# MLP pass of the fused GNN kernel: per-edge sum of node term and gathered source row moved from VectorE to TensorE accumulation in PSUM

A Trainium2 kernel in raw Bass, reviewed for correctness before it was run.

## The reference

~~~python
import numpy as np
import jax
import jax.numpy as jnp
def _softmax(x, axis=-1):
    return jax.nn.softmax(x, axis=axis)
def _gelu(x):
    return jax.nn.gelu(x, approximate=True)
def _silu(x):
    return jax.nn.silu(x)
def _sigmoid(x):
    return jax.nn.sigmoid(x)
def _layernorm(x, axis=-1, eps=1e-05):
    m = jnp.mean(x, axis=axis, keepdims=True)
    v = jnp.var(x, axis=axis, keepdims=True)
    return (x - m) / jnp.sqrt(v + eps)
def _scatter_add(tgt, idx, src, axis=0):
    return tgt.at[idx].add(src)
def _segment_sum(src, seg, n):
    return jax.ops.segment_sum(src, seg, n)
kernel_name = 'mk_gnn_preln_d4_gnn_r8_73004a'
def setup_inputs(seed: int=0):
    np.random.seed(seed)
    _w = jnp.asarray
    def _rec_inputs():
        import jax
        import jax.numpy as jnp
        _gk = jax.random.key(seed)
        x = -8.776e-05 + 1 * jax.random.normal(jax.random.fold_in(_gk, 1), (5000, 128), jnp.float32)
        _s = jax.random.randint(jax.random.fold_in(_gk, 2), (40000,), 0, 5000, jnp.int32)
        _d = jax.random.randint(jax.random.fold_in(_gk, 3), (40000,), 0, 5000, jnp.int32)
        _loop = jnp.arange(5000, dtype=jnp.int32)
        src = jnp.concatenate([_s, _d, _loop])
        dst = jnp.concatenate([_d, _s, _loop])
        _o = jnp.argsort(dst, stable=True)
        src = src[_o]
        dst = dst[_o]
        return (x, src, dst)
    x, src, dst = _rec_inputs()
    def _L0_gnn_setup():
        import jax, jax.numpy as jnp
        import numpy as np
        N = 5000
        E = 80000
        F_IN = 128
        F_OUT = 128
        EPS = 1e-06
        key = jax.random.key(seed)
        k1, k2, k3, k4, k5 = jax.random.split(key, 5)
        x = jax.random.normal(k1, (N, F_IN), dtype=jnp.float32)
        row = jax.random.randint(k2, (E,), 0, N, dtype=jnp.int32)
        col = jax.random.randint(k3, (E,), 0, N, dtype=jnp.int32)
        W = jax.random.normal(k4, (F_OUT, F_IN), dtype=jnp.float32) * (1.0 / np.sqrt(F_IN))
        b = jax.random.normal(k5, (F_OUT,), dtype=jnp.float32) * 0.01
        return {'x': x, 'row': row, 'col': col, 'W': W, 'b': b}
    _L0_gnn_all = _L0_gnn_setup()
    _L0_gnn_in = {k: v for k, v in _L0_gnn_all.items() if k in ('W', 'b')}
    del _L0_gnn_all
    def _L1_gnn_setup():
        import jax, jax.numpy as jnp
        import numpy as np
        N_NODES = 6250
        N_EDGES = 100000
        D = 128
        key = jax.random.key(seed)
        ks = jax.random.split(key, 6)
        feat = jax.random.normal(ks[0], (N_NODES, D), dtype=jnp.float32)
        src = jax.random.randint(ks[1], (N_EDGES,), 0, N_NODES)
        dst = jax.random.randint(ks[2], (N_EDGES,), 0, N_NODES)
        W_edge = jax.random.normal(ks[3], (D, 2 * D), dtype=jnp.float32) * (1.0 / np.sqrt(2 * D))
        W_node = jax.random.normal(ks[4], (D, D), dtype=jnp.float32) * (1.0 / np.sqrt(D))
        b_node = jax.random.normal(ks[5], (D,), dtype=jnp.float32) * 0.01
        return {'feat': feat, 'src': src, 'dst': dst, 'W_edge': W_edge, 'W_node': W_node, 'b_node': b_node}
    _L1_gnn_all = _L1_gnn_setup()
    _L1_gnn_in = {k: v for k, v in _L1_gnn_all.items() if k in ('W_edge', 'W_node', 'b_node')}
    del _L1_gnn_all
    def _L2_gnn_setup():
        import jax, jax.numpy as jnp
        import numpy as np
        N_NODES = 6250
        HEADS = 16
        HEAD_DIM = 8
        IN_DIM = 128
        HID = HEADS * HEAD_DIM
        NEG_SLOPE = 0.2
        def _gat_conv(x, src, dst, W, a_src, a_dst, bias):
            N = x.shape[0]
            xh = (x @ W).reshape(N, HEADS, HEAD_DIM)
            al_s = jnp.einsum('nhc,hc->nh', xh, a_src)
            al_d = jnp.einsum('nhc,hc->nh', xh, a_dst)
            e = jax.nn.leaky_relu(al_s[src] + al_d[dst], NEG_SLOPE)
            m = jax.ops.segment_max(e, dst, num_segments=N)
            m = jnp.where(jnp.isfinite(m), m, 0.0)
            ex = jnp.exp(e - m[dst])
            denom = jax.ops.segment_sum(ex, dst, num_segments=N)
            alpha = ex / (denom[dst] + 1e-16)
            msg = xh[src] * alpha[:, :, None]
            out = jax.ops.segment_sum(msg, dst, num_segments=N)
            return out.reshape(N, HID) + bias
        key = jax.random.key(seed)
        ks = jax.random.split(key, 12)
        s = 1.0 / np.sqrt(IN_DIM)
        s2 = 1.0 / np.sqrt(HID)
        return {'x': jax.random.normal(ks[0], (N_NODES, IN_DIM), jnp.float32), 'edge_index': jax.random.randint(ks[1], (2, 100000), 0, N_NODES, jnp.int64), 'W1': jax.random.normal(ks[2], (IN_DIM, HID), jnp.float32) * s, 'a_src1': jax.random.normal(ks[3], (HEADS, HEAD_DIM), jnp.float32) * s, 'a_dst1': jax.random.normal(ks[4], (HEADS, HEAD_DIM), jnp.float32) * s, 'b1': jnp.zeros((HID,), jnp.float32), 'W2': jax.random.normal(ks[5], (HID, HID), jnp.float32) * s2, 'a_src2': jax.random.normal(ks[6], (HEADS, HEAD_DIM), jnp.float32) * s2, 'a_dst2': jax.random.normal(ks[7], (HEADS, HEAD_DIM), jnp.float32) * s2, 'b2': jnp.zeros((HID,), jnp.float32)}
    _L2_gnn_all = _L2_gnn_setup()
    _L2_gnn_in = {k: v for k, v in _L2_gnn_all.items() if k in ('W1', 'a_src1', 'a_dst1', 'b1', 'W2', 'a_src2', 'a_dst2', 'b2')}
    del _L2_gnn_all
    def _L3_gnn_setup():
        import jax, jax.numpy as jnp
        import numpy as np
        N = 6250
        E = 100000
        D_IN = 128
        HEADS = 2
        C = 64
        key = jax.random.key(seed)
        ks = jax.random.split(key, 10)
        scale = 1.0 / np.sqrt(D_IN)
        x = jax.random.normal(ks[0], (N, D_IN), dtype=jnp.float32)
        edge_index = jax.random.randint(ks[1], (2, E), 0, N, dtype=jnp.int64)
        Wq = jax.random.normal(ks[2], (D_IN, HEADS * C), dtype=jnp.float32) * scale
        Wk = jax.random.normal(ks[3], (D_IN, HEADS * C), dtype=jnp.float32) * scale
        Wv = jax.random.normal(ks[4], (D_IN, HEADS * C), dtype=jnp.float32) * scale
        Wskip = jax.random.normal(ks[5], (D_IN, HEADS * C), dtype=jnp.float32) * scale
        bq = jnp.zeros((HEADS * C,), dtype=jnp.float32)
        bk = jnp.zeros((HEADS * C,), dtype=jnp.float32)
        bv = jnp.zeros((HEADS * C,), dtype=jnp.float32)
        bskip = jnp.zeros((HEADS * C,), dtype=jnp.float32)
        return {'x': x, 'edge_index': edge_index, 'Wq': Wq, 'bq': bq, 'Wk': Wk, 'bk': bk, 'Wv': Wv, 'bv': bv, 'Wskip': Wskip, 'bskip': bskip}
    _L3_gnn_all = _L3_gnn_setup()
    _L3_gnn_in = {k: v for k, v in _L3_gnn_all.items() if k in ('Wq', 'bq', 'Wk', 'bk', 'Wv', 'bv', 'Wskip', 'bskip')}
    del _L3_gnn_all
    return {'x': x, 'src': src, 'dst': dst, 'L0_gnn_W': _L0_gnn_in['W'], 'L0_gnn_b': _L0_gnn_in['b'], 'L1_gnn_W_edge': _L1_gnn_in['W_edge'], 'L1_gnn_W_node': _L1_gnn_in['W_node'], 'L1_gnn_b_node': _L1_gnn_in['b_node'], 'L2_gnn_W1': _L2_gnn_in['W1'], 'L2_gnn_a_src1': _L2_gnn_in['a_src1'], 'L2_gnn_a_dst1': _L2_gnn_in['a_dst1'], 'L2_gnn_b1': _L2_gnn_in['b1'], 'L2_gnn_W2': _L2_gnn_in['W2'], 'L2_gnn_a_src2': _L2_gnn_in['a_src2'], 'L2_gnn_a_dst2': _L2_gnn_in['a_dst2'], 'L2_gnn_b2': _L2_gnn_in['b2'], 'L3_gnn_Wq': _L3_gnn_in['Wq'], 'L3_gnn_bq': _L3_gnn_in['bq'], 'L3_gnn_Wk': _L3_gnn_in['Wk'], 'L3_gnn_bk': _L3_gnn_in['bk'], 'L3_gnn_Wv': _L3_gnn_in['Wv'], 'L3_gnn_bv': _L3_gnn_in['bv'], 'L3_gnn_Wskip': _L3_gnn_in['Wskip'], 'L3_gnn_bskip': _L3_gnn_in['bskip']}
def reference(x, src, dst, L0_gnn_W, L0_gnn_b, L1_gnn_W_edge, L1_gnn_W_node, L1_gnn_b_node, L2_gnn_W1, L2_gnn_a_src1, L2_gnn_a_dst1, L2_gnn_b1, L2_gnn_W2, L2_gnn_a_src2, L2_gnn_a_dst2, L2_gnn_b2, L3_gnn_Wq, L3_gnn_bq, L3_gnn_Wk, L3_gnn_bk, L3_gnn_Wv, L3_gnn_bv, L3_gnn_Wskip, L3_gnn_bskip):
    import jax
    import jax.numpy as jnp
    def _L0_gnn_ref(x, row, col, W, b):
        import jax, jax.numpy as jnp
        import numpy as np
        N = 5000
        E = 80000
        F_IN = 128
        F_OUT = 128
        EPS = 1e-06
        neigh_sum = jax.ops.segment_sum(x[col], row, num_segments=N)
        deg = jax.ops.segment_sum(jnp.ones((row.shape[0],), x.dtype), row, num_segments=N)
        neighbor_mean = neigh_sum / (deg[:, None] + EPS)
        return neighbor_mean @ W.T + b
    def _L1_gnn_ref(feat, src, dst, W_edge, W_node, b_node):
        import jax, jax.numpy as jnp
        import numpy as np
        N_NODES = 6250
        N_EDGES = 100000
        D = 128
        N = feat.shape[0]
        eh = jnp.concatenate([feat[src], feat[dst]], axis=1) @ W_edge.T
        eh = jax.nn.relu(eh)
        s = jax.ops.segment_sum(eh, dst, num_segments=N)
        cnt = jax.ops.segment_sum(jnp.ones((dst.shape[0],), feat.dtype), dst, num_segments=N)[:, None]
        h = jnp.where(cnt > 0, s / jnp.maximum(cnt, 1.0), 0.0)
        return jax.nn.relu(h @ W_node.T + b_node)
    def _L2_gnn_ref(x, edge_index, W1, a_src1, a_dst1, b1, W2, a_src2, a_dst2, b2):
        import jax, jax.numpy as jnp
        import numpy as np
        N_NODES = 6250
        HEADS = 16
        HEAD_DIM = 8
        IN_DIM = 128
        HID = HEADS * HEAD_DIM
        NEG_SLOPE = 0.2
        def _gat_conv(x, src, dst, W, a_src, a_dst, bias):
            N = x.shape[0]
            xh = (x @ W).reshape(N, HEADS, HEAD_DIM)
            al_s = jnp.einsum('nhc,hc->nh', xh, a_src)
            al_d = jnp.einsum('nhc,hc->nh', xh, a_dst)
            e = jax.nn.leaky_relu(al_s[src] + al_d[dst], NEG_SLOPE)
            m = jax.ops.segment_max(e, dst, num_segments=N)
            m = jnp.where(jnp.isfinite(m), m, 0.0)
            ex = jnp.exp(e - m[dst])
            denom = jax.ops.segment_sum(ex, dst, num_segments=N)
            alpha = ex / (denom[dst] + 1e-16)
            msg = xh[src] * alpha[:, :, None]
            out = jax.ops.segment_sum(msg, dst, num_segments=N)
            return out.reshape(N, HID) + bias
        N = x.shape[0]
        loops = jnp.arange(N, dtype=edge_index.dtype)
        src = jnp.concatenate([edge_index[0], loops])
        dst = jnp.concatenate([edge_index[1], loops])
        h = jax.nn.elu(_gat_conv(x, src, dst, W1, a_src1, a_dst1, b1))
        h = _gat_conv(h, src, dst, W2, a_src2, a_dst2, b2)
        return h
    def _L3_gnn_ref(x, edge_index, Wq, bq, Wk, bk, Wv, bv, Wskip, bskip):
        import jax, jax.numpy as jnp
        import numpy as np
        N = 6250
        E = 100000
        D_IN = 128
        HEADS = 2
        C = 64
        n = x.shape[0]
        src, dst = (edge_index[0], edge_index[1])
        q = (x @ Wq + bq).reshape(n, HEADS, C)
        k = (x @ Wk + bk).reshape(n, HEADS, C)
        v = (x @ Wv + bv).reshape(n, HEADS, C)
        alpha = (q[dst] * k[src]).sum(-1) * (1.0 / np.sqrt(C)).astype(np.float32)
        m = jax.ops.segment_max(alpha, dst, num_segments=n)
        a = jnp.exp(alpha - m[dst])
        denom = jax.ops.segment_sum(a, dst, num_segments=n)
        agg = jax.ops.segment_sum(a[:, :, None] * v[src], dst, num_segments=n)
        agg = agg / jnp.maximum(denom, 1e-16)[:, :, None]
        out = agg.reshape(n, HEADS * C) + (x @ Wskip + bskip)
        return out
    edge_index = jnp.stack([src, dst])
    h = jnp.maximum(_layernorm(x, axis=-1), 0.0)
    x = x + _L0_gnn_ref(h, src, dst, L0_gnn_W, L0_gnn_b)
    h = jnp.maximum(_layernorm(x, axis=-1), 0.0)
    x = x + _L1_gnn_ref(h, src, dst, L1_gnn_W_edge, L1_gnn_W_node, L1_gnn_b_node)
    h = jnp.maximum(_layernorm(x, axis=-1), 0.0)
    x = x + _L2_gnn_ref(h, edge_index, L2_gnn_W1, L2_gnn_a_src1, L2_gnn_a_dst1, L2_gnn_b1, L2_gnn_W2, L2_gnn_a_src2, L2_gnn_a_dst2, L2_gnn_b2)
    h = jnp.maximum(_layernorm(x, axis=-1), 0.0)
    x = x + _L3_gnn_ref(h, edge_index, L3_gnn_Wq, L3_gnn_bq, L3_gnn_Wk, L3_gnn_bk, L3_gnn_Wv, L3_gnn_bv, L3_gnn_Wskip, L3_gnn_bskip)
    return x
_drawn_inputs = setup_inputs
def setup_inputs(seed=0):
    import zlib
    import numpy as np
    out = dict(_drawn_inputs(seed))
    spreads = {'L2_gnn_b1': (0.0, 0.1),
     'L2_gnn_b2': (0.0, 0.1),
     'L3_gnn_bq': (0.0, 0.8),
     'L3_gnn_bk': (0.0, 2.0),
     'L3_gnn_bv': (0.0, 0.1),
     'L3_gnn_bskip': (0.0, 0.1)}
    factors = {'L0_gnn_b': 5.805,
     'L1_gnn_b_node': 7.231,
     'L2_gnn_a_src1': 4.073,
     'L2_gnn_a_dst1': 32.59,
     'L2_gnn_a_src2': 45.053,
     'L2_gnn_a_dst2': 171.363}
    for name, (base, spread) in spreads.items():
        noise = np.random.default_rng([zlib.crc32(name.encode()), seed]).standard_normal(out[name].shape)
        drawn = base * np.exp(spread * noise) if base else spread * noise
        out[name] = jnp.asarray(drawn.astype(out[name].dtype))
    for name, factor in factors.items():
        out[name] = (out[name] * factor).astype(out[name].dtype)
    return out
~~~

## The kernel before

This version passed the check below.

Parts that the change does not touch are left out, as marked.

~~~python
from contextlib import ExitStack
import concourse.bass as bass
from concourse import mybir
F32 = mybir.dt.float32
BF16 = mybir.dt.bfloat16
I32 = mybir.dt.int32
ALU = mybir.AluOpType
ACT = mybir.ActivationFunctionType
AX = mybir.AxisListType
P = 128
G = 8
RING = 4
H = 2
SLOTS = 8
BIG = 1.0e30
LN_EPS = 1e-5
MEAN_EPS = 1e-6
SOFTMAX_EPS = 1e-16
class Count:
    def __init__(self, sem, per=1, by=1):
        self.sem, self.per, self.by, self.base = sem, per, by, 0
    def __call__(self, r, k=None):
        return self.sem, (r * self.per + (self.per if k is None else k + 1)) * self.by + self.base
    def close(self, rounds):
        self.base += rounds * self.per * self.by
class Place:
    def __init__(self, i, k, g, n):
        self.i, self.k, self.g, self.n = i, k, g, n
        self.q = k % 2
    def plus(self, d):
        at = self.k + d
        return Place(self.i + at // RING, at % RING, self.g + d, self.n)
    def has(self, d):
        return not isinstance(self.g, int) or 0 <= self.g + d < self.n
def sweep(eng, n, turn, early=0, late=0, tail=0):
    head = -(-late // RING) if late else 1
    last = (n - max(early, tail)) // RING
# ... lines 38 to 44 left out
def program(nc, x, src, dst, w0, b0, w_edge, w_node, b_node, w1, as1, ad1, b1, w2, as2, ad2, b2,
            wq, bq, wk, bk, wv, bv, wskip, bskip, out):
    N, D = x.shape
    E = src.shape[0]
    T = -(-E // P)
    NB = -(-N // P)
    NP = NB * P
    STEPS = T + NB - 1
    NG = -(-STEPS // G)
    SC = -(-(NG * G) // P)
    SP_ = SC * P
    NT = -(-T // G)
    FULL, REST = N // P, N % P
    UNITS = NB // H
    HEADS1, HEADS3 = as1.shape[0], 2
    Q_SCALE = float(D // HEADS3) ** -0.5
    DH = D + HEADS1
    PLACES, STRIDE, BANK = 9, 170, 512
    assert D == P and NB % G == 0 and REST and NG * G == STEPS and NG % RING == 0
    assert NT % RING == 0 and T % G == 1 and NT + RING <= NG
    first_drams = {h: nc.dram_tensor(f"first_dram{h}", [SP_ * h, P], F32, kind="Internal").ap()
                   for h in (HEADS1, HEADS3)}
    dst_pad = nc.dram_tensor("dst_pad", [(T + 1) * P], I32, kind="Internal").ap()
    src_pad = nc.dram_tensor("src_pad", [(T + 1) * P], I32, kind="Internal").ap()
    hot_drams = [nc.dram_tensor(name, [NG * P, G * P], BF16, kind="Internal").ap() for name in ("onehots", "onehots_turned")]
    block_dram = nc.dram_tensor("block_dram", [SP_], I32, kind="Internal").ap()
    src_steps = nc.dram_tensor("src_steps", [P, SP_], I32, kind="Internal").ap()
    tables = [nc.dram_tensor(f"table{i}", [NP, w], F32, kind="Internal").ap()
              for i, w in enumerate((D, D, D + HEADS1, D + HEADS1, 2 * D))]
    ctx = ExitStack()
    with ctx:
        def sb(name, shape, dt=F32):
            return ctx.enter_context(nc.sbuf_tensor(name, shape, dt))
        def sem(name):
            return ctx.enter_context(nc.semaphore(name))
        X = sb("X", [P, NB, D])
# ... lines 81 to 102 left out
        GT = flatG.rearrange("p (r g w) -> p r g w", r=RING, g=G)
# ... lines 104 to 112 left out
        O = sb("O", [P, 2, G, P])
# ... lines 114 to 116 left out
        V = sb("V", [P, 2, G, DH])
# ... lines 118 to 135 left out
        psT = ctx.enter_context(nc.psum_tensor("psT", [P, G, P], BF16))
        psDS = ctx.enter_context(nc.psum_tensor("psDS", [P, 3 * BANK], F32))
        psD = psDS[:, 0:2 * BANK].rearrange("p (g e) -> p g e", g=G)
        psS = psDS[:, 2 * BANK:3 * BANK]
        psA = ctx.enter_context(nc.psum_tensor("psA", [P, G, 256], F32))
# ... lines 141 to 148 left out
        def heads(ap, h):
            return ap.rearrange("p g (h c) -> p g h c", h=h)
        def at_block(t, b, w):
            return t[:, bass.ds(b, 1), 0:w].rearrange("p o w -> p (o w)")
        apart_sem = sem("apart")
        def apart(eng):
            eng.sem_inc(apart_sem, 1)
        reg_sets = {}
        def loaded(eng, which, table, g, n, most, of=None, for_waits=False):
            if (eng.engine, which) not in reg_sets:
                reg_sets[eng.engine, which] = [eng.alloc_register(f"{which}_{j}") for j in range(n)]
# ... lines 160 to 220 left out
        WHOLE, MORE, LEFT = E // P // P, E // P % P, E % P
# ... lines 222 to 224 left out
        WG = [wbuf[:, 1, 0:D + 2 * HEADS1], wbuf[:, 1, 2 * D:3 * D + 2 * HEADS1]]
        WX = wbuf[:, 2, :]
        e_rows = dst_pad.rearrange("(t e) -> t e", e=P)
        s_rows = src_pad.rearrange("(t e) -> t e", e=P)
        with nc.Block() as block:
# ... lines 230 to 259 left out
            def _(eng):
# ... lines 261 to 266 left out
                eng.memset(X[:, FULL, :], 0.0).then_inc(c_sem, 1)
                eng.memset(ident[:, :], 0.0).then_inc(c_sem, 1)
                eng.memset(hmask[:, :], 1.0).then_inc(c_sem, 1)
                for k, value in enumerate((0.0, 1.0, -BIG, LN_EPS)):
# ... lines 271 to 284 left out
            def _(eng):
                eng.wait_ge(c_sem, 15)
                eng.tensor_copy(iota, iota_i).then_inc(c_sem, 1)
                eng.tensor_copy(identb[:, :], ident[:, :]).then_inc(c_sem, 1)
                eng.memset(zerob[:, :], 0.0).then_inc(c_sem, 1)
                eng.memset(newM[:, :, :], -BIG).then_inc(c_sem, 1)
# ... lines 291 to 305 left out
        TILES, FRESH = 1, 2
        TILE_SRC, SRC, SLOTS_, LAST = 1, 2, 3, 4
# ... lines 308 to 311 left out
        with nc.Block() as block:
# ... lines 313 to 406 left out
            def _(eng):
# ... lines 408 to 410 left out
                eng.dma_start(block_dram.rearrange("(c p) -> p c", p=P), tb_i[:, 1, :],
                              allow_slow_non_contiguous=True).then_inc(block_stored, 16)
                eng.wait_ge(block_stored, 16)
                eng.dma_start(blk[:, :], block_dram.rearrange("(a s) -> a s", a=1)).then_inc(block_loaded, 16)
                eng.wait_ge(prepared, marks["src out"])
                eng.dma_start(src_steps.rearrange("p (c s) -> p c s", c=SC), tile_rows).then_inc(first_stored, 16)
# ... lines 417 to 562 left out
        def copy_turned(eng, n, after, c):
            eng.wait_ge(*after(n.u))
            eng.copy(n.YT, n.turned).then_inc(c.sem, 1)
        def close(counts, rounds):
            for c in counts:
                c.close(rounds)
# ... lines 569 to 593 left out
        FIRST = (T - 1) // G
# ... lines 595 to 612 left out
        class SumToMlp:
            home, last, per_turn = in_sum_pass, 7, 8
            counts = (made, xnew, *norm_counts, flip2, lhs2, made2, kept, noted_rows)
            def __init__(self, table):
                self.table = table
            def vector(self, eng, unit):
                if n := unit(1):
                    complete(eng, counted, n.u)
# ... lines 621 to 634 left out
                if n := unit(7):
                    eng.wait_ge(*kept(n.u))
                    eng.tensor_copy(n.at(nodeQ), n.ps[:, :, D:2 * D]).then_inc(noted_rows.sem, 1)
            def scalar(self, eng, unit):
                if n := unit(7):
# ... lines 640 to 646 left out
                if n := unit(2):
                    norm_root(eng, n)
            def tensor(self, eng, unit):
                if n := unit(6):
                    eng.wait_ge(*lhs2(n.u))
# ... lines 652 to 667 left out
        class MlpToGat:
            home, last, per_turn = in_mlp_pass, 7, 8
            counts = (made, biased, xnew, *norm_counts, flip2, lhs2, made2, kept)
            def __init__(self, table):
                self.table = table
            def vector(self, eng, unit):
                if n := unit(1):
                    own_shares(eng, n, 1.0, ALU.max)
# ... lines 676 to 691 left out
            def scalar(self, eng, unit):
# ... lines 693 to 698 left out
                if n := unit(2):
                    norm_root(eng, n)
            def tensor(self, eng, unit):
                if n := unit(6):
                    eng.wait_ge(*lhs2(n.u))
# ... lines 704 to 713 left out
            def over(self):
                close(self.counts, UNITS)
                close((own, shared), NB // G)
                rows_stored.close(2 * UNITS)
        def begin_units(eng, phase, of, p, half):
            if half or not isinstance(p.g, int) or not NG - RING <= p.g < NG:
                return
# ... lines 721 to 742 left out
        FIRST_LATE = (NG - 2) * G - (T - 1)
# ... lines 744 to 751 left out
        def shares_early_2(eng):
            s, m, own_s, w = (t[:, early_blocks, :] for t in (shares, nodeM, nodeS, sums_of_weights))
            eng.wait_ge(*early(0, 2))
            eng.wait_ge(*early_exp(0, 0))
            eng.wait_ge(*added(NG - 3))
            eng.tensor_tensor(s.unsqueeze(3), w, m.unsqueeze(3), ALU.mult).then_inc(early.sem, 1)
            eng.wait_ge(*early(0, 3))
# ... lines 759 to 807 left out
        LATE_TICK = 6
# ... lines 809 to 816 left out
        class GatToGat:
# ... lines 818 to 825 left out
            def vector_2(self, eng):
                pass
            def vector(self, eng):
                eng.wait_ge(*added(NG - 1))
                for t, unit in enumerate(units(8)):
                    if t == LATE_TICK:
# ... lines 832 to 843 left out
            def gpsimd(self, eng):
                shares_early_2(eng)
                shares_early_4(eng)
                for u in range(UNITS):
                    n = Unit(u)
                    shares_known(eng, u)
                    eng.wait_ge(*sums(NG - 1))
                    slot_free(eng, n, lhs2)
                    weighed_self(eng, n)
            def scalar(self, eng):
                shares_exp(eng)
                for unit in units(8):
                    if n := unit(8):
                        gat_rows(eng, n)
                    if n := unit(3):
                        eng.wait_ge(*flip2(n.u))
                        eng.activation(n.Y2, n.turned, ACT.Relu, bias=acol[:, 5:6], scale=-1.0).then_inc(raised.sem, 1)
                        eng.wait_ge(*raised(n.u))
                        eng.activation(n.Y2, n.Y2, ACT.Exp, scale=-1.0).then_inc(powered.sem, 1)
            def tensor(self, eng):
                for unit in units(8):
                    if n := unit(6):
# ... lines 866 to 882 left out
        class GatToDot:
# ... lines 884 to 891 left out
            def vector_2(self, eng):
                pass
            def vector(self, eng):
                eng.wait_ge(*added(NG - 1))
                for t, unit in enumerate(units(9, in_two_banks)):
                    if t == LATE_TICK:
# ... lines 898 to 916 left out
            def gpsimd(self, eng):
# ... lines 918 to 920 left out
                for u in range(UNITS):
                    n = Unit(u)
                    shares_known(eng, u)
                    eng.wait_ge(*sums(NG - 1))
                    slot_free(eng, n, biased)
                    weighed_self(eng, n)
                    eng.wait_ge(*own_row(u))
                    eng.tensor_tensor(n.at(X), n.at(X), n.Y2, ALU.add).then_inc(biased.sem, 1)
            def scalar(self, eng):
                shares_exp(eng)
                for unit in units(9, in_two_banks):
                    if n := unit(8):
                        eng.wait_ge(*made3(n.u))
                        eng.activation(n.at(nodeQ), n.front[:, :, 0:D], ACT.Copy, scale=Q_SCALE).then_inc(lowered.sem, 1)
                    if n := unit(5):
                        eng.wait_ge(*flip2(n.u))
# ... lines 937 to 939 left out
                    if n := unit(1):
                        norm_root(eng, n)
            def tensor(self, eng):
                for unit in units(9, in_two_banks):
                    if n := unit(7):
# ... lines 945 to 967 left out
        class DotToOut:
            counts = (own, denom, mean, xnew)
            EARLY = 4
# ... lines 971 to 978 left out
            def vector_2(self, eng):
                eng.wait_ge(*added(NG - 2))
                for u in range(self.EARLY):
                    self.unit(eng, u)
            def vector(self, eng):
                eng.wait_ge(*added(NG - 1))
                for u in range(self.EARLY, UNITS):
                    self.unit(eng, u)
# ... lines 987 to 992 left out
            def scalar(self, eng):
                pass
            def tensor(self, eng):
                pass
            def sync(self, eng):
# ... lines 998 to 1005 left out
            def over(self):
                close(self.counts, UNITS)
        def fetch_groups(eng, n, table, release):
            tables_stored(eng)
            def turn(p):
                eng.wait_ge(*release(p.g - RING))
                eng.wait_ge(*index(p.g))
                apart(eng)
                for j in range(G):
                    eng.indirect_dma_start(
                        out=GT[:, p.k, j, 0:table.shape[1]], out_offset=None, in_=table,
                        in_offset=bass.IndirectOffsetOnAxis(ap=srcI[:, p.k, j:j + 1], axis=0),
                    ).then_inc(ring_tiles[p.k].sem, 16)
            sweep(eng, n, turn)
        def fetch_tiles(eng, table, over):
            tables_stored(eng)
            to = by_tiles(table.shape[1])[1]
            def has_landed(n):
                eng.wait_ge(*ring_tiles[n % RING](n // RING, min(G, T - n * G) - 1))
                eng.sem_inc(landed.sem, 1)
            for n in range(NT):
                k = n % RING
                if n >= RING:
                    eng.wait_ge(*over(loaded(eng, "over", tiles_over, n - RING, 1, NG - 1, for_waits=True)[0]))
                    apart(eng)
                for t in range(n * G, min(n * G + G, T)):
                    eng.indirect_dma_start(
                        out=to[:, t % (RING * G), :], out_offset=None, in_=table,
                        in_offset=bass.IndirectOffsetOnAxis(ap=srcT[:, t:t + 1], axis=0),
                    ).then_inc(ring_tiles[k].sem, 16)
                    if t % G == G // 2 and n:
                        has_landed(n - 1)
            if T % G <= G // 2:
                has_landed(NT - 2)
            has_landed(NT - 1)
        def landed_steps(eng, p, of):
            ring = by_tiles(D)[1]
            last = isinstance(p.g, int) and p.g == NG - 1
            at = loaded(eng, "slots", slots_of_steps, p.g, G, RING * G - 1)
            need = loaded(eng, "need", tiles_needed, p.g, 2, NT - 1, for_waits=True)
            parts = [(0, G // 2, need[0]), (G // 2, G, need[1])]
            if last:
                parts = [(0, G - 1, loaded(eng, "needed_last", tiles_needed, 2 * NG, 1, NT - 1, for_waits=True)[0]), (G - 1, G, NT - 1)]
            for a, z, group in parts:
                eng.wait_ge(*landed(group))
                for j in range(a, z):
                    ins = of(j, ring[:, bass.ds(at[j], 1), :].rearrange("p o w -> p (o w)"))
            return ins
        def tiles_closed():
            landed.close(NT)
            for k in range(RING):
                ring_tiles[k].base += 16 * len([t for t in range(T) if t // G % RING == k])
        def copy_index(eng, p):
            if not (isinstance(p.i, int) and p.i <= 0):
                eng.wait_ge(*ring_tiles[p.k](p.i - 1))
            eng.copy(srcI[:, p.k, :], srcT[:, bass.ds(p.g * G, G)]).then_inc(index.sem, 1)
        def turn_32(eng, p):
            eng.wait_ge(*ring_hotT[p.k](p.i))
            eng.wait_ge(*toedge(p.g - 2))
            eng.copy(Ot32[:, p.q, :, :], Ot[:, p.k, :, :]).then_inc(turned32.sem, 1)
        def rows_to_edges(eng, p, b, half=None):
            if not half:
                eng.wait_ge(*turned32(p.g))
                eng.wait_ge(*prodded(p.g - 1))
            for j in range(G) if half is None else range(half * G // 2, (half + 1) * G // 2):
                ins = eng.matmul(psD[:, j, :], Ot32[:, p.q, j, :], at_block(nodeQ, b[j], D), start=True, stop=True)
            if half != 0:
                ins.then_inc(toedge.sem, 1)
        def load_hots(eng, p, rows_free, turned_free):
            for c in rows_free:
                eng.wait_ge(*c(p.g - RING))
                apart(eng)
            eng.dma_start(Ob[:, p.k, :, :], hot_drams[0][bass.ds(p.g * P, P), :].rearrange("p (g e) -> p g e", g=G))\
               .then_inc(ring_hot[p.k].sem, 16)
            for c in turned_free:
                eng.wait_ge(*c(p.g - RING))
                apart(eng)
            eng.dma_start(Ot[:, p.k, :, :], hot_drams[1][bass.ds(p.g * P, P), :].rearrange("p (g e) -> p g e", g=G))\
               .then_inc(ring_hotT[p.k].sem, 16)
        def add_to_x(eng, c):
            for q in range(4):
                part = X[:, q * NB // 4:(q + 1) * NB // 4, :]
                eng.tensor_tensor(part, part, bias[:, c:c + 1, :].to_broadcast([P, NB // 4, D]), ALU.add).then_inc(leaned.sem, 1)
            leaned.close(1)
        def hots_closed():
            for k in range(RING):
                for c in (ring_hot, ring_hotT):
                    c[k].close(NG // RING)
        turned_sums = flatA[:, 0:G * P].rearrange("p (n e) -> p n e", e=P)
        degrees = flatA[:, 2 * BANK:2 * BANK + G]
        one = top(consts[:, 1, :])
        def zero_places(eng):
            for a in range(0, G * P, BANK):
                eng.matmul(flatA[:, a:a + BANK], zerob[0:1, 0:P], zerob[0:1, 0:BANK], start=True, stop=False,
                           skip_group_check=True)
        def sum_of_step(eng, place, rows, hot, last):
            to = turned_sums[:, bass.ds(place, 1), :].rearrange("p o e -> p (o e)")
            return eng.matmul(to, rows, hot, start=False, stop=last, skip_group_check=True)
        def add_group(eng, p, count):
            b = loaded(eng, "block", blk, p.g, 1, NB - 1, G)
            a = acc[:, bass.ds(b[0], G), 0:D]
            eng.wait_ge(*sums(p.g))
            if count:
                d = deg[:, bass.ds(b[0], G)]
                eng.wait_ge(*counted(p.g - 1))
                eng.tensor_tensor(d, d, degrees, ALU.add).then_inc(counted.sem, 1)
            eng.wait_ge(*added(p.g - 1))
            eng.tensor_tensor(a, a, turned_sums, ALU.add).then_inc(added.sem, 1)
        def restart(eng):
            eng.memset(acc[:, 0:NB, :], 0.0).then_inc(restarted.sem, 1)
            eng.wait_ge(*restarted(0))
            restarted.close(1)
        def sum_pass(table, phase):
            with nc.Block() as block:
# ... lines 1120 to 1139 left out
                def _(eng):
                    def turn(p):
                        if p.has(1):
                            a = p.plus(1)
                            eng.wait_ge(*onehot(a.g))
                            eng.wait_ge(*sums(a.g - 2))
                            eng.copy(O[:, a.q, :, :], Ob[:, a.k, :, :]).then_inc(onehot32.sem, 1)
                            eng.wait_ge(*turned(a.g))
                            if not (isinstance(a.i, int) and a.i <= 0):
# ... lines 1149 to 1155 left out
                def _(eng):
# ... lines 1157 to 1159 left out
                    def turn(p):
                        if p.has(2):
                            a = p.plus(2)
                            eng.wait_ge(*turned(a.g - RING))
                            eng.wait_ge(*onehot32(a.g - RING))
                            eng.wait_ge(*sums(a.g - RING))
                            if not (isinstance(a.i, int) and a.i <= 0):
                                eng.wait_ge(*ring_hot[a.k](a.i - 1))
# ... lines 1168 to 1172 left out
                        if p.has(-1):
                            add_group(eng, p.plus(-1), True)
                        if p.has(0):
                            eng.wait_ge(*sums(p.g - RING))
                            landed_steps(eng, p, lambda j, rows: eng.tensor_copy(by_tiles(D)[0][:, p.k, j, :], rows)).then_inc(copied.sem, 1)
                        for half in range(2):
                            begin_units(eng, phase, phase.vector, p, half)
                    sweep(eng, NG, turn, early=2, late=1)
                    rest_of_units(eng, phase, phase.vector)
                @block.tensor
                def _(eng):
                    def turn(p):
                        if p.has(1):
                            a = p.plus(1)
                            eng.wait_ge(*onehot(a.g))
                            eng.wait_ge(*onehotT(a.g - 1))
                            for j in range(G):
                                ins = eng.transpose(psT[:, j, :], Ob[:, a.k, j, :], identb[:, :])
                            ins.then_inc(turned.sem, 1)
                        begin_units(eng, phase, phase.tensor, p, 0)
                        if p.has(0):
                            eng.wait_ge(*onehot32(p.g))
                            eng.wait_ge(*added(p.g - 1))
                            eng.wait_ge(*counted(p.g - 1))
                            place = loaded(eng, "places", blk_rel, p.g, G, G - 1)
                            zero_places(eng)
                            eng.matmul(degrees, zerob[0:1, 0:P], zerob[0:1, 0:G], start=True, stop=False, skip_group_check=True)
                            for j in range(G):
                                eng.matmul(degrees[:, bass.ds(place[j], 1)], Ob[:, p.k, j, :], one, start=False,
                                           stop=j == G - 1, skip_group_check=True)
                            eng.wait_ge(*copied(p.g))
                            for j in range(G):
                                ins = sum_of_step(eng, place[j], by_tiles(D)[0][:, p.k, j, :], O[:, p.q, j, :], j == G - 1)
                            ins.then_inc(sums.sem, 1)
                        begin_units(eng, phase, phase.tensor, p, 1)
                    sweep(eng, NG, turn, early=1)
                    rest_of_units(eng, phase, phase.tensor)
            close((onehot, turned, onehotT, onehot32, sums, counted, copied, added), NG)
            tiles_closed()
            hots_closed()
            phase.over()
        def mlp_pass(table, phase):
            with nc.Block() as block:
                @block.gpsimd
                def _(eng):
                    fetch_tiles(eng, table, prodded)
                @block.sync
                def _(eng):
                    sweep(eng, NG, lambda p: load_hots(eng, p, (onehot32,), (turned32,)))
                    eng.wait_ge(*landed(NT - 1))
                    eng.dma_start(srcT[:, :], src_steps).then_inc(src_loaded, 16)
                    phase.sync(eng)
                @block.scalar
                def _(eng):
                    def turn(p):
                        if p.has(1):
                            a = p.plus(1)
                            turn_32(eng, a)
                            eng.wait_ge(*ring_hot[a.k](a.i))
                            eng.wait_ge(*sums(a.g - 2))
                            eng.copy(O[:, a.q, :, :], Ob[:, a.k, :, :]).then_inc(onehot32.sem, 1)
                        begin_units(eng, phase, phase.scalar, p, 0)
                        if p.has(1):
                            eng.wait_ge(*prodded(a.g))
                            eng.wait_ge(*sums(a.g - 2))
                            eng.activation(V[:, a.q, :, 0:D], prod[:, :, :], ACT.Relu).then_inc(values.sem, 1)
                        begin_units(eng, phase, phase.scalar, p, 1)
                    sweep(eng, NG, turn, early=1)
                    rest_of_units(eng, phase, phase.scalar)
                @block.vector
                def _(eng):
                    tables_stored(eng)
                    restart(eng)
                    def turn(p):
                        if p.has(-1):
                            add_group(eng, p.plus(-1), False)
                        begin_units(eng, phase, phase.vector, p, 0)
                        if p.has(1):
                            a = p.plus(1)
                            eng.wait_ge(*toedge(a.g))
                            eng.wait_ge(*values(a.g - 1))
                            landed_steps(eng, a, lambda j, rows: eng.tensor_tensor(prod[:, j, :], psD[:, j, :], rows, ALU.add))\
                                .then_inc(prodded.sem, 1)
                        begin_units(eng, phase, phase.vector, p, 1)
                    sweep(eng, NG, turn, early=1, late=1)
                    rest_of_units(eng, phase, phase.vector)
                @block.tensor
                def _(eng):
                    def turn(p):
                        if p.has(1):
                            a = p.plus(1)
                            rows_to_edges(eng, a, loaded(eng, "blocks", blk, a.g, G, NB - 1))
                        begin_units(eng, phase, phase.tensor, p, 0)
                        if p.has(0):
                            eng.wait_ge(*onehot32(p.g))
                            eng.wait_ge(*added(p.g - 1))
                            place = loaded(eng, "places", blk_rel, p.g, G, G - 1)
                            zero_places(eng)
                            eng.wait_ge(*values(p.g))
                            for j in range(G):
                                ins = sum_of_step(eng, place[j], V[:, p.q, j, 0:D], O[:, p.q, j, :], j == G - 1)
                            ins.then_inc(sums.sem, 1)
                        begin_units(eng, phase, phase.tensor, p, 1)
                    sweep(eng, NG, turn, early=1)
                    rest_of_units(eng, phase, phase.tensor)
            close((onehot32, turned32, toedge, prodded, values, sums, added), NG)
            tiles_closed()
            hots_closed()
            phase.over()
        def softmax_pass(kind, table, h, phase, to_x=None):
            gat = kind == "gat"
            HG, C = h * G, D // h
            VW = D + h
            f0 = 0 if gat else D
            flatT = psT[:, :, :].rearrange("p g e -> p (g e)").bitcast(F32)
            logT, segR = flatT[0:HG, 0:P], flatT[:, P:P + HG]
            maxima = psS[:, 0:G * (h + 1)].rearrange("p (g w) -> p g w", g=G)
            edge_max = psS[:, 256:256 + HG].rearrange("p (g h) -> p g h", g=G)
            dst_logits = psD[:, :, :].rearrange("p g e -> p (g e)")[:, 0:HG].rearrange("p (g h) -> p g h", g=G)
            factors = flatA[:, 3 * BANK:3 * BANK + HG].rearrange("p (g h) -> p g h", g=G)
            sums_at, last_sums_at = flatA[:, 0:3 * BANK], psDS[:, :]
            places, last_places = (t.rearrange("p (m e) -> p m e", e=BANK)[:, :, 0:3 * STRIDE]
                                   .rearrange("p m (n w) -> p m n w", w=STRIDE)[:, :, :, 0:VW] for t in (sums_at, last_sums_at))
            def is_last(p):
                return isinstance(p.g, int) and p.g == NG - 1
            def by_head(ap):
                return ap.rearrange("p (g h) -> p g h", g=G)
            def by_step(ap):
                return ap.rearrange("p (h g) -> p h g", g=G)
            def act_stage(eng, p):
                b = loaded(eng, "staged", blk, p.g, G, NB - 1)
                if isinstance(p.g, int) and p.g == 0:
                    eng.wait_ge(*parted(0))
                eng.wait_ge(*toedge(p.g - 2))
                apart(eng)
                for j in range(G):
                    ins = eng.copy(stageD[:, p.q, j, :], nodeD[:, bass.ds(b[j], 1), :, :].rearrange("p o k w -> p (o k w)"))
                ins.then_inc(staged.sem, 1)
            def act_onehot32(eng, p):
                eng.wait_ge(*ring_hot[p.k](p.i))
                eng.wait_ge(*sums(p.g - 2))
                eng.copy(O[:, p.q, :, :], Ob[:, p.k, :, :]).then_inc(onehot32.sem, 1)
            def act_flags(eng, p):
                eng.wait_ge(*nmax(p.g - 2))
                eng.copy(lastmax2[:, p.q, :, h:h + 1], lastT[:, bass.ds(p.g * G, G)].unsqueeze(2)).then_inc(flagged.sem, 1)
                eng.wait_ge(*newMed(p.g - 2))
                eng.copy(by_step(reset[:, p.q, 0, 0:HG]), ahead[:, bass.ds(p.g, 1), :].to_broadcast([P, h, G]))
                eng.copy(by_step(reset[:, p.q, 1, 0:HG]), back[:, bass.ds(p.g, 1), :].to_broadcast([P, h, G]))\
                   .then_inc(resets.sem, 1)
            def act_note(eng, p):
                b = loaded(eng, "blocks", blk, p.g, G, NB - 1)
                eng.wait_ge(*newMed(p.g))
                apart(eng)
                for j in range(G):
# ... lines 1327 to 1330 left out
                    apart(eng)
                    eng.copy(at_block(nodeM, b[j], h), by_step(newM[:, p.q, 0:HG])[:, :, j]).then_inc(noted.sem, 1)
            def act_rescale(eng, p):
                eng.wait_ge(*drop(p.g))
                eng.wait_ge(*scaled(p.g - 2))
                eng.activation(resc[:, p.q, 0:h], diff[:, p.q, 0:h], ACT.Exp).then_inc(rescale.sem, 1)
            def act_empty(eng, p):
                if is_last(p):
                    eng.wait_ge(*prodded(p.g))
                    eng.wait_ge(*belowed(p.g))
                else:
                    eng.wait_ge(*added(p.g - 1))
                apart(eng)
                eng.copy(last_places if is_last(p) else places, consts[:, 0:1, :].unsqueeze(1).to_broadcast([P, 3, 3, VW]))\
                   .then_inc(emptied.sem, 1)
            def act_weight(eng, p):
                eng.wait_ge(*bound(p.g))
                eng.wait_ge(*values(p.g - 1))
                eng.activation(factors, by_head(below[:, p.q, 0:HG]), ACT.Exp).then_inc(factor.sem, 1)
                eng.wait_ge(*sums(p.g - 2))
                v = V[:, p.q, :, 0:VW].rearrange("p g (h c) -> p g h c", h=h)
                eng.activation(v[:, :, :, C:C + 1], by_head(below[:, p.q, 0:HG]).unsqueeze(3), ACT.Exp).then_inc(weight.sem, 1)
            def pe_toedge(eng, p):
                eng.wait_ge(*staged(p.g))
                eng.wait_ge(*ring_hotT[p.k](p.i))
                eng.wait_ge(*prodded(p.g - 1))
                for j in range(G):
                    for part in range(3):
                        ins = eng.matmul(dst_logits[:, j, :], Ot[:, p.k, j, :], stageD[:, p.q, j, part * h:(part + 1) * h],
                                         start=part == 0, stop=part == 2)
                ins.then_inc(toedge.sem, 1)
            def pe_logitT(eng, p):
                eng.wait_ge(*logit(p.g))
                eng.wait_ge(*lastmaxed(p.g - 1))
                eng.transpose(logT, lg[:, p.q, 0:HG], ident[:, :]).then_inc(logitT.sem, 1)
            def pe_segT(eng, p):
                eng.wait_ge(*segmax(p.g))
                if HG < P:
                    apart(eng)
                eng.transpose(segR, seg[0:HG, p.q, :], ident[0:HG, 0:HG]).then_inc(segT.sem, 1)
            def pe_maxima(eng, p):
                eng.wait_ge(*ring_hot[p.k](p.i))
# ... lines 1373 to 1389 left out
            def pe_sums(eng, p, off):
                eng.wait_ge(*values(p.g))
                eng.wait_ge(*weight(p.g))
                eng.wait_ge(*onehot32(p.g))
                eng.wait_ge(*emptied(p.g))
                apart(eng)
                for j in range(G):
                    to = (last_sums_at if is_last(p) else sums_at)[:, bass.ds(off[j], VW)]
                    ins = eng.matmul(to, O[:, p.q, j, :], V[:, p.q, j, 0:VW], start=False,
                                     stop=j == G - 1, skip_group_check=True)
                ins.then_inc(sums.sem, 1)
            def dve_parts(eng):
                rest = shares
# ... lines 1403 to 1411 left out
            def dve_prod(eng, p):
                eng.wait_ge(*ring_tiles[p.k](p.i))
                eng.wait_ge(*toedge(p.g))
                if gat:
                    eng.tensor_tensor(by_head(lg2[:, 0:HG]), dst_logits, GT[:, p.k, :, D:D + h], ALU.add)\
                       .then_inc(prodded.sem, 1)
                else:
                    eng.tensor_tensor(prod[:, :, :], psD[:, :, :], GT[:, p.k, :, 0:D], ALU.mult).then_inc(prodded.sem, 1)
            def dve_logit(eng, p):
                eng.wait_ge(*prodded(p.g))
                eng.wait_ge(*belowed(p.g - 2))
                if gat:
# ... lines 1424 to 1485 left out
            def dve_values(eng, p):
                eng.wait_ge(*factor(p.g))
                eng.wait_ge(*sums(p.g - 2))
                v = V[:, p.q, :, 0:VW].rearrange("p g (h c) -> p g h c", h=h)
                eng.tensor_tensor(v[:, :, :, 0:C], heads(GT[:, p.k, :, f0:f0 + D], h), wide(factors, C), ALU.mult)\
                   .then_inc(values.sem, 1)
            def dve_add(eng, p):
                b = loaded(eng, "block", blk, p.g, 1, NB - 1, G)
                a = at_block(acc, b[0], VW).rearrange("p (h c) -> p h c", h=h)
                eng.wait_ge(*rescale(p.g))
                eng.wait_ge(*added(p.g - 1))
                eng.tensor_tensor(a, a, wide(resc[:, p.q, 0:h], C + 1), ALU.mult).then_inc(scaled.sem, 1)
                eng.wait_ge(*sums(p.g))
                eng.wait_ge(*scaled(p.g))
                to = acc[:, bass.ds(b[0], PLACES), 0:VW].rearrange("p (m n) w -> p m n w", n=3)
                eng.tensor_tensor(to, to, last_places if is_last(p) else places, ALU.add).then_inc(added.sem, 1)
            with nc.Block() as block:
                @block.gpsimd
# ... lines 1504 to 1652 left out
INPUTS = ["x", "src", "dst", "L0_gnn_W", "L0_gnn_b", "L1_gnn_W_edge", "L1_gnn_W_node", "L1_gnn_b_node",
# ... lines 1654 to 1656 left out
def kernel(**inputs):
# ... lines 1658 to 1662 left out
    for name in INPUTS:
        a = np.ascontiguousarray(inputs[name])
        arrays[f"in_{name}"] = a
        args.append(nc.dram_tensor(f"in_{name}", a.shape, mybir.dt.from_np(a.dtype), kind="ExternalInput").ap())
    shape = inputs["x"].shape
    out = nc.dram_tensor("out", shape, F32, kind="ExternalOutput").ap()
# ... lines 1669 to 1672 left out
~~~

## The change

The change takes the per-edge addition in `mlp_pass` away from the Vector engine. TensorE first spreads the destination rows of `nodeQ` to edges with the one-hot matmul. It then accumulates the gathered source rows into the same `psD` columns through an identity matmul. ScalarE applies Relu straight from PSUM into `V`, the gather ring is released by `toedge`, and the Vector engine keeps only the accumulation into `acc` and its share of the unit work.

~~~diff
--- before.py
+++ after.py
@@ -1047,8 +1047,10 @@
             if last:
                 parts = [(0, G - 1, loaded(eng, "needed_last", tiles_needed, 2 * NG, 1, NT - 1, for_waits=True)[0]), (G - 1, G, NT - 1)]
             for a, z, group in parts:
                 eng.wait_ge(*landed(group))
+                if eng.engine == nc.tensor.engine:
+                    apart(eng)
                 for j in range(a, z):
                     ins = of(j, ring[:, bass.ds(at[j], 1), :].rearrange("p o w -> p (o w)"))
             return ins
         def tiles_closed():
@@ -1214,9 +1216,9 @@
         def mlp_pass(table, phase):
             with nc.Block() as block:
                 @block.gpsimd
                 def _(eng):
-                    fetch_tiles(eng, table, prodded)
+                    fetch_tiles(eng, table, toedge)
                 @block.sync
                 def _(eng):
                     sweep(eng, NG, lambda p: load_hots(eng, p, (onehot32,), (turned32,)))
                     eng.wait_ge(*landed(NT - 1))
@@ -1232,11 +1234,11 @@
                             eng.wait_ge(*sums(a.g - 2))
                             eng.copy(O[:, a.q, :, :], Ob[:, a.k, :, :]).then_inc(onehot32.sem, 1)
                         begin_units(eng, phase, phase.scalar, p, 0)
                         if p.has(1):
-                            eng.wait_ge(*prodded(a.g))
+                            eng.wait_ge(*toedge(a.g))
                             eng.wait_ge(*sums(a.g - 2))
-                            eng.activation(V[:, a.q, :, 0:D], prod[:, :, :], ACT.Relu).then_inc(values.sem, 1)
+                            eng.activation(V[:, a.q, :, 0:D], psD[:, :, :], ACT.Relu).then_inc(values.sem, 1)
                         begin_units(eng, phase, phase.scalar, p, 1)
                     sweep(eng, NG, turn, early=1)
                     rest_of_units(eng, phase, phase.scalar)
                 @block.vector
@@ -1245,24 +1247,24 @@
                     restart(eng)
                     def turn(p):
                         if p.has(-1):
                             add_group(eng, p.plus(-1), False)
-                        begin_units(eng, phase, phase.vector, p, 0)
-                        if p.has(1):
-                            a = p.plus(1)
-                            eng.wait_ge(*toedge(a.g))
-                            eng.wait_ge(*values(a.g - 1))
-                            landed_steps(eng, a, lambda j, rows: eng.tensor_tensor(prod[:, j, :], psD[:, j, :], rows, ALU.add))\
-                                .then_inc(prodded.sem, 1)
-                        begin_units(eng, phase, phase.vector, p, 1)
-                    sweep(eng, NG, turn, early=1, late=1)
+                        for half in range(2):
+                            begin_units(eng, phase, phase.vector, p, half)
+                    sweep(eng, NG, turn, late=1)
                     rest_of_units(eng, phase, phase.vector)
                 @block.tensor
                 def _(eng):
                     def turn(p):
                         if p.has(1):
                             a = p.plus(1)
-                            rows_to_edges(eng, a, loaded(eng, "blocks", blk, a.g, G, NB - 1))
+                            b = loaded(eng, "blocks", blk, a.g, G, NB - 1)
+                            eng.wait_ge(*turned32(a.g))
+                            eng.wait_ge(*values(a.g - 1))
+                            def both_rows(j, rows):
+                                eng.matmul(psD[:, j, :], Ot32[:, a.q, j, :], at_block(nodeQ, b[j], D), start=True, stop=False)
+                                return eng.matmul(psD[:, j, :], ident[:, :], rows, start=False, stop=True)
+                            landed_steps(eng, a, both_rows).then_inc(toedge.sem, 1)
                         begin_units(eng, phase, phase.tensor, p, 0)
                         if p.has(0):
                             eng.wait_ge(*onehot32(p.g))
                             eng.wait_ge(*added(p.g - 1))
@@ -1274,9 +1276,9 @@
                             ins.then_inc(sums.sem, 1)
                         begin_units(eng, phase, phase.tensor, p, 1)
                     sweep(eng, NG, turn, early=1)
                     rest_of_units(eng, phase, phase.tensor)
-            close((onehot32, turned32, toedge, prodded, values, sums, added), NG)
+            close((onehot32, turned32, toedge, values, sums, added), NG)
             tiles_closed()
             hots_closed()
             phase.over()
         def softmax_pass(kind, table, h, phase, to_x=None):
~~~

## The check

The check is the build for the chip, then a run in the instruction-level simulator with its race detector on. The run must end, and the outputs must be finite and agree with the reference within bounds. The ways it can end:

A. it passes
B. a data race: two accesses to the same memory (SBUF, PSUM or DRAM) that nothing orders, a PSUM bank conflict among them
C. a semaphore race: a wait that different increments can meet, or an increment or clear that is not ordered with a wait and can change what the wait sees
D. deadlock or hang: instructions wait on each other for ever, whether the build finds the cycle, the simulator stops, or the run times out
E. NaN or inf turns up in an output or on the way
F. wrong values: finite, but they differ from the reference by more than the check allows
G. a read of memory that was never written or still holds another tile's data, or an access out of bounds
H. the build refuses the kernel: no space, an operand or instruction that the hardware rules do not allow, or a check of the builder such as low-precision accumulation
I. the chip stops the program with an error

## The review, before the run

Sizes: E = 85000, T = 665, NB = 40, NG = 88, NT = 84, RING = 4, UNITS = 20.

**PSUM `psD`.** TensorE writes group g after `eng.wait_ge(*values(a.g - 1))`, and ScalarE reads it after `eng.wait_ge(*toedge(a.g))`. Every Relu increments `values`, so the two alternate. Four 128-column outputs share a bank, and `start=True` clears the written-bits of the whole bank (the Trainium skill, "PSUM — Partial Sum Buffer"). Each pair of matmuls on column block j finishes before j+1 starts, so no open sum loses its bits. Safe.

**Operands.** `ident` is the fp32 identity already used to transpose fp32 logits. `ident.T @ rows` gives [edge, D], the layout of the one-hot product. A non-finite row would now spread over the partitions, but it would already have spread in `sum_of_step`. Safe.

**Gather ring.** TensorE reads it after `landed(group)`. The last matmul of a group increments `toedge`, and `fetch_tiles(eng, table, toedge)` waits for it with the same group numbers as before. Safe.

**`Ot32`, `O`, `V`.** `turn_32` waits `toedge(p.g - 2)`. Both `O` and `V` wait `sums(a.g - 2)`. Safe.

**Counts.** `toedge`, `values`, `turned32`, `onehot32`, `sums` and `added` each rise once per group and are closed by NG. `prodded` no longer rises and is no longer closed, so its base stays right for the softmax passes. The visible code of this pass has no remaining wait on it.

**Registers.** TensorE gains registers for `slots`, `need` and `needed_last`. This probably fits, but the limit is not shown. `needed_last` needs an integer p.g. TensorE keeps `early=1`, so `a.g == 87` comes from an unrolled turn. Safe.

**Edge cycle in steady state.** ScalarE turn p gives `turned32(p+1)`. TensorE gives `toedge(p+1)`, ScalarE gives `values(p+1)`, and TensorE gives `sums(p)` after `added(p-1)`. Vector turn p provides `added(p-1)` from `sums(p-1)`. There is no cycle here.

**Vector sweep: the place that deserves the least trust.** The call went from `early=1, late=1` to `sweep(eng, NG, turn, late=1)`. In `sweep`, `last = (n - max(early, tail)) // RING`.
- With `early=1` this is 87 // 4 = 21. The run-time loop then stops at group 83, and groups 84 to 87 are unrolled with integer `p.g`.
- With `early=0` and `tail=0` it is 88 // 4 = 22. Groups 84 to 87 then fall inside the loop, where `p.g` is a run-time value. Only the late turn 88 is unrolled.

The body of `sweep` after that line is hidden, but this reading fits `has` and the integer tests on `p.g`.

`begin_units` returns when `not isinstance(p.g, int) or not NG - RING <= p.g < NG`. On the Vector engine every call now returns: the loop turns are not integers, the head is 0 to 3, and 88 is outside the range. ScalarE and TensorE still use `early=1`, so they do begin units in turns 84 to 87.

Those unit stages wait on Vector work. ScalarE's `norm_root` at `unit(2)` follows the Vector stage at `unit(1)`, and TensorE's `unit(6)` waits `lhs2(n.u)`. The Vector engine reaches any unit only in `rest_of_units`, after `add_group(87)`, which waits `sums(87)`. That in turn needs ScalarE's `values(87)`, issued in turn 86, and TensorE's turn 87. Both engines would stand in front of these, waiting for unit 0.

The order is a cycle whether `rest_of_units` resumes where `begin_units` stopped or starts from a fixed tick. In the latter case the first ticks are never run at all. Only a `begin_units` with no Vector dependency in its four turns would escape, and `per_turn` of 8 with `last` of 7 makes that unlikely. `tail=1` in the call would restore the unrolled turns.

A 9%, B 4%, C 2%, D 76%, E 1%, F 2%, G 1%, H 4%, I 1%

Forecast: D

## The result

The version deadlocked.

~~~text
DeadlockException: Deadlock detected!
simulate(): machine quiescent with 21 timeline(s) still parked — deadlock:
  core 0 I-11059: parked on SemWait { wait: SyncWait { sync_type: semaphore, id: 179, ant_name: Some("kept"), wait_mode: sem_ge_imm, wait_value: Some(21), wait_reg: None }, receive_overhead_ns: 0 }
  core 0 I-11249: parked on SemWait { wait: SyncWait { sync_type: semaphore, id: 171, ant_name: Some("aggregated"), wait_mode: sem_ge_imm, wait_value: Some(41), wait_reg: None }, receive_overhead_ns: 8 }
  core 0 I-11251: parked on DeviceAcquire { device: Engine { engine: Activation, component: WAIT_STAGE }, role: OTHER, parts: DeviceParts { mask: 65535, mode: 0 } }
  core 0 I-11252: parked on DeviceAcquire { device: Engine { engine: Activation, component: WAIT_STAGE }, role: OTHER, parts: DeviceParts { mask: 65535, mode: 0 } }
  core 0 I-11254: parked on DeviceAcquire { device: Engine { engine: Activation, component: WAIT_STAGE }, role: OTHER, parts: DeviceParts { mask: 65535, mode: 0 } }
  core 0 I-11256: parked on DeviceAcquire { device: Engine { engine: Activation, component: WAIT_STAGE }, role: OTHER, parts: DeviceParts { mask: 65535, mode: 0 } }
  core 0 I-11258: parked on DeviceAcquire { device: Engine { engine: Activation, component: WAIT_STAGE }, role: OTHER, parts: DeviceParts { mask: 65535, mode: 0 } }
  core 0 I-11259: parked on DeviceAcquire { device: Engine { engine: Activation, component: WAIT_STAGE }, role: OTHER, parts: DeviceParts { mask: 65535, mode: 0 } }
  core 0 I-11261: parked on DeviceAcquire { device: Engine { engine: Activation, component: WAIT_STAGE }, role: OTHER, parts: DeviceParts { mask: 65535, mode: 0 } }
  core 0 I-11263: parked on DeviceAcquire { device: Engine { engine: Activation, component: WAIT_STAGE }, role: OTHER, parts: DeviceParts { mask: 65535, mode: 0 } }
  core 0 I-11269: parked on DeviceAcquire { device: Engine { engine: Activation, component: ISSUE_QUEUE }, role: OTHER, parts: DeviceParts { mask: 65535, mode: 0 } }
  core 0 I-11561: parked on SemWait { wait: SyncWait { sync_type: semaphore, id: 138, ant_name: Some("sums"), wait_mode: sem_ge_reg, wait_value: None, wait_reg: Some("DVE_tmp_11558") }, receive_overhead_ns: 11 }
  core 0 I-14232: parked on DeviceAcquire { device: Engine { engine: PE, component: WAIT_STAGE }, role: OTHER, parts: DeviceParts { mask: 65535, mode: 0 } }
  core 0 I-14232: parked on SemWait { wait: SyncWait { sync_type: semaphore, id: 175, ant_name: Some("normed"), wait_mode: sem_ge_imm, 
~~~

## The repair

A later version passed the same check. Against the failing version:

~~~diff
--- before.py
+++ after.py
@@ -1244,19 +1244,19 @@
                 @block.vector
                 def _(eng):
                     tables_stored(eng)
                     restart(eng)
                     def turn(p):
                         if p.has(-1):
                             add_group(eng, p.plus(-1), False)
                         for half in range(2):
                             begin_units(eng, phase, phase.vector, p, half)
-                    sweep(eng, NG, turn, late=1)
+                    sweep(eng, NG, turn, late=1, tail=1)
                     rest_of_units(eng, phase, phase.vector)
                 @block.tensor
                 def _(eng):
                     def turn(p):
                         if p.has(1):
                             a = p.plus(1)
                             b = loaded(eng, "blocks", blk, a.g, G, NB - 1)
                             eng.wait_ge(*turned32(a.g))
                             eng.wait_ge(*values(a.g - 1))
~~~

## Why

**The fault.** It is in the Vector engine's call, which went from `sweep(eng, NG, turn, early=1, late=1)` to `sweep(eng, NG, turn, late=1)`. The edge addition left this engine, so `early=1` looked unneeded. `early` also feeds `last = (n - max(early, tail)) // RING`.

With NG = 88 and RING = 4, the old call gives 87 // 4 = 21. Groups 84 to 87 stay outside the run-time loop and carry an integer `p.g`. The new call gives 88 // 4 = 22. Those four groups then run inside the loop, and after it only late turn 88 is unrolled.

`begin_units` returns when `not isinstance(p.g, int) or not NG - RING <= p.g < NG`. Groups 84 to 87 are the only ones it accepts. On the Vector engine they are no longer integers, and 88 is out of range. Every call returns, and no Vector unit work begins before `rest_of_units`. ScalarE and TensorE keep `early=1`, so both still begin units in turns 84 to 87.

**The order in code.**
- Vector: the loop turns come first, each waiting in `add_group` for the `sums` of the group before. Any unit work comes after the loop.
- TensorE: in each turn, the half-0 `begin_units` stands before the `sum_of_step` matmuls that raise `sums`. The half-1 call stands after them.
- ScalarE: the half-0 `begin_units` stands before the Relu that raises `values`.

ScalarE and TensorE park in unit work that needs the Vector engine's unit results. The edge work behind them is not issued. `sums` stops, Vector's loop turn waits on it, and the unit work that would free the others does not come before that wait in Vector's own stream.

**The message.** Vector is parked on `sums` with `sem_ge_reg` and `DVE_tmp_11558`, so it is in a run-time turn. The unit waits are immediates: by instruction numbers the Activation queue sits behind `aggregated` at 41, and PE is at `normed`. `kept` at 21 fits unit 0 after one earlier close by UNITS = 20.

`sums(83)` is raised in TensorE turn 83, before any unit begins. Vector therefore passed turn 84 and is in one of turns 85 to 87.

**The repair.** Its single line is `sweep(eng, NG, turn, late=1, tail=1)`. `max(0, 1)` restores 87 // 4 = 21, so turns 84 to 87 are unrolled again and Vector starts its units beside the other engines. This removes the deadlock and does not silence a check.

The identity matmul, the Relu read of `psD`, the ring release by `toedge`, the `apart` mark and the dropped close of `prodded` are all kept in the version that passed. None of them caused this.

**Not settled.** The rest of `sweep` and `begin_units` is left out, as are the instructions that raise `aggregated` and `normed`. The engines of the `kept` and `aggregated` entries are not named, and the message breaks off inside the `normed` entry. The exact Vector turn, and which turn holds TensorE and ScalarE, stay open.

## On a chip

It would very likely hang on a chip too: the deadlock lies in the instruction streams and not in a checker's rule. The Trainium skill's "Debugging Trainium Hangs" lists an unsatisfiable set of semaphore waits as a cause of hangs at kernel level. No chip run is shown.

## The review in hindsight

The review was right, in both the letter and the cause. The deciding step was computing `last` for the old and the new arguments, 87 // 4 = 21 against 88 // 4 = 22. It then put groups 84 to 87 through the integer test in `begin_units`. It also named `tail=1`, the argument the repair adds.

One detail was looser. To show TensorE depending on Vector, it cited "TensorE's `unit(6)` waits `lhs2(n.u)`". The tool shows PE parked on `normed`, a wait in code left out above, and, by instruction numbers, Activation behind `aggregated`. The direction of the dependency was right, but the named semaphore was not the one that stopped PE. The escape it left open rested on the hidden part of `begin_units`, which the printed code could not close.

## What to carry to other kernels

When work leaves one engine's loop body, check what else the loop helper derives from the argument being dropped. Here a look-ahead count also fixed how many last turns were unrolled. Compute the loop bounds on every engine that must run the same interleaved work, before and after, and put the boundary trips through each test of the form `isinstance(p.g, int)`. If one engine skips a stage that the others enter, look whether its copy of that work is never run at all or stands behind a wait that those engines must satisfy.
